# A change to a kernel

A Trainium2 kernel in raw Bass. Each change is traced through the code before it is run; then its result is given, and at the end why.

## The inputs

From the reference program:

~~~python
kernel_name = 'mk_gps_d2_gnn_r8_1a3e74'
~~~

The reference program's inputs, by name, type and shape:

~~~text
x: float32 [6250, 256]
src: int32 [200000]
dst: int32 [200000]
edge_weight: float32 [200000]
L0_gnn_Wq: float32 [256, 25]
L0_gnn_bq: float32 [25]
L0_gnn_Wk: float32 [256, 25]
L0_gnn_bk: float32 [25]
L0_mix_Wqkv: float32 [768, 256]
L0_mix_ln1_g: float32 [256]
L0_mix_ln1_b: float32 [256]
L0_mix_W1: float32 [256, 256]
L0_mix_b1: float32 [256]
L0_mix_W2: float32 [256, 256]
L0_mix_b2: float32 [256]
L0_mix_ln2_g: float32 [256]
L0_mix_ln2_b: float32 [256]
L0_ffn_attention_mask: float32 [8, 1, 1, 512]
L0_ffn_wr: float32 [256, 1]
L0_ffn_br: float32 [1]
L0_ffn_w1: float32 [256, 1024]
L0_ffn_b1: float32 [1024]
L0_ffn_w2: float32 [1024, 256]
L0_ffn_b2: float32 [256]
L1_gnn_W: float32 [256, 256]
L1_gnn_b: float32 [256]
L1_mix_Wq: float32 [256, 256]
L1_mix_Wk: float32 [256, 256]
L1_mix_Wv: float32 [256, 256]
L1_mix_Wm: float32 [256, 256]
L1_mix_W1: float32 [512, 512]
L1_mix_W2: float32 [512, 256]
L1_mix_g1: float32 [256]
L1_mix_b1: float32 [256]
L1_mix_g2: float32 [256]
L1_mix_b2: float32 [256]
L1_ffn_Wr: float32 [256, 8]
L1_ffn_br: float32 [8]
L1_ffn_W1: float32 [8, 256, 512]
L1_ffn_b1: float32 [8, 512]
L1_ffn_W2: float32 [8, 512, 256]
L1_ffn_b2: float32 [8, 256]
L1_ffn_gamma: float32 [256]
L1_ffn_beta: float32 [256]
~~~

## The kernel

This version passes the check below. Parts that the changes do not touch are left out, as marked.

~~~python
import concourse.bass as bass
from concourse import mybir
from contextlib import ExitStack
import numpy as np
F32 = mybir.dt.float32
I32 = mybir.dt.int32
BF16 = mybir.dt.bfloat16
U16 = mybir.dt.uint16
ALU = mybir.AluOpType
ACT = mybir.ActivationFunctionType
AX = mybir.AxisListType
P = 128
N, D, E = 6250, 256, 200000
KF = D // P
B = 125
NB = N // B
CH = 2
NC = NB // CH
TOK = CH * B
# ... lines 20 to 23 left out
EC = EP // P
# ... lines 25 to 32 left out
LN_EPS, ATT_EPS = 1e-5, 1e-6
TOPK = N // 2 - 1
SLOT = 17
# ... lines 36 to 38 left out
R, R_DVE = 5, 3
class Steps:
    def __init__(self, eng, sem):
        self.eng, self.sem, self.base, self.n = eng, sem, 0, 0
# ... lines 43 to 46 left out
    def mark(self, ins):
        ins.then_inc(self.sem, 1)
        self.n += 1
    def all(self):
        self.eng.wait_ge(self.sem, self.base + self.n)
# ... lines 52 to 55 left out
    def __init__(self, eng, times, steps=None, per=0):
        self.eng, self.times, self.steps, self.per = eng, times, steps, per
# ... lines 58 to 71 left out
def gps_kernel(nc, A, out):
    ctx = ExitStack()
    phase_sems = []
    def sem(name):
        held = nc.semaphore(name)
        phase_sems.append((held, held.__enter__()))
        return phase_sems[-1][1]
    def pool_dma_sem(name):
        return ctx.enter_context(nc.semaphore(name))
    def end_phase():
        with nc.Block() as block:
            @block.sync
            def _(sp):
                for _, s in phase_sems:
                    sp.sem_clear(s)
        while phase_sems:
            phase_sems.pop()[0].__exit__(None, None, None)
    def sb(c, name, shape, dt=F32):
        return c.enter_context(nc.sbuf_tensor(name, shape, dt))
    def pb(c, name, shape=(P, 512), dt=F32):
        return c.enter_context(nc.psum_tensor(name, list(shape), dt))
    def one(ap):
        return ap.rearrange("p a n -> p (a n)")
    def rows(dram):
        return dram.rearrange("(b p) d -> p b d", p=B)
    table0 = nc.dram_tensor("table0", [N, D + SMALL], F32).ap()
    table1 = nc.dram_tensor("table1", [N, D], F32).ap()
# ... lines 99 to 101 left out
    with ctx:
        ident = sb(ctx, "ident", [P, P])
        ones = sb(ctx, "ones", [P, P])
# ... lines 105 to 118 left out
        X = sb(ctx, "X", [B, NB, D])
        room = sb(ctx, "room", [P, NB, D])
        U = room[0:B, :, :]
# ... lines 122 to 134 left out
        cls, base, pace = piece(NB + 1), piece(NB + 1), piece(2)
        class Places:
            def __init__(self, dve, steps, blk, base, pos, posi, first, n):
                self.dve, self.st, self.cols, self.n = dve, steps, slice(first, first + n), n
                self.blk, self.base, self.pos, self.posi = blk, base, pos, posi
# ... lines 140 to 208 left out
                loaded = [sem(f"head_loaded_{n}") for n in ("dst", "src", "wgt")]
# ... lines 210 to 364 left out
                    def _(sp):
                        with sp.If(sp.value_load(fallen[0:1, 0:1], min_val=0, max_val=EP) > 0):
                            sp.wait_ge(pos_done, 1)
                            sp.dma_start(spill_pos[0], blki[:, :]).then_inc(stored, 16)
                            sp.wait_ge(stored, 16)
                            mv.sp(sp)
                    @block.gpsimd
                    def _(pool):
                        with pool.If(pool.value_load(fallen[0:1, 0:1], min_val=0, max_val=EP) > 0):
                            mv.pool(pool)
        class Mover:
            def __init__(self, name, which, at, turns, sent, before):
                self.which, self.at, self.turns = which, at, turns
                self.sent, self.before = sent, before
                if turns:
                    self.filled = [sem(f"{name}_filled{h}") for h in range(2)]
                    self.settled = sem(name + "_settled")
# ... lines 382 to 405 left out
        def mover(name, turns):
            mv = Mover(name, 1, moved[0], turns, sent, 8 * moved[0])
            moved[0] += 2 * SLOT * turns
            return mv
        def layer_norm(name, src, dst, affine=None, into=None, plus=None, turns=0):
            with ExitStack() as c:
                stats = sb(c, name + "_stats", [B, NB, 6])
                mean = sb(c, name + "_mean", [B, NB])
                half = sb(c, name + "_half", [B, NB])
                var = sb(c, name + "_var", [B, NB])
                rstd = sb(c, name + "_rstd", [B, NB])
                gain = sb(c, name + "_gain", [B, D])
                offset = sb(c, name + "_offset", [B, D])
                shift = sb(c, name + "_shift", [B, NB])
                own, var_done, sd_done, loaded, plus_done, shift_done, scaled = (
                    sem(name + x) for x in ("_own", "_var", "_sd", "_loaded", "_plus", "_shift", "_scaled"))
                mv = mover(name, turns)
                with nc.Block() as block:
                    @block.sync
                    def _(sp):
                        if affine:
                            sp.dma_start(gain[:, :], affine[0].partition_broadcast(B)).then_inc(loaded, 16)
                            sp.dma_start(offset[:, :], affine[1].partition_broadcast(B)).then_inc(loaded, 16)
                        mv.sp(sp)
# ... lines 430 to 445 left out
                    def _(act):
                        act.wait_ge(var_done, 1)
                        act.activation(rstd[:, :], var[:, :], ACT.Sqrt, bias=eps[0:B, 0:1]).then_inc(sd_done, 1)
                        if not affine:
                            act.wait_ge(shift_done, 1)
                            with loop(act, NB // R) as t:
                                for i in range(R_DVE, R):
                                    r = bass.ds(t * R + i, 1)
                                    act.activation(one(dst[0:B, r, :]), one(src[0:B, r, :]), ACT.Identity, bias=shift[:, r], scale=rstd[:, r])
                    @block.vector
                    def _(dve):
# ... lines 457 to 468 left out
                        dve.scalar_tensor_tensor(var[:, :], var[:, :], 1.0 / D, half[:, :], ALU.mult, ALU.add).then_inc(var_done, 1)
                        dve.wait_ge(sd_done, 1)
                        st(dve.reciprocal(rstd[:, :], rstd[:, :]))
                        if affine:
                            dve.wait_ge(loaded, 32)
                            with loop(dve, NB // R, st, R) as t:
# ... lines 475 to 479 left out
                                for i in range(R):
                                    r = bass.ds(t * R + i, 1)
                                    s = one(src[0:B, r, :])
                                    dve.scalar_tensor_tensor(s, s, rstd[:, r], offset[:, :], ALU.mult, ALU.add).then_inc(scaled, 1)
                        else:
                            dve.scalar_tensor_tensor(shift[:, :], mean[:, :], -1.0, rstd[:, :], ALU.mult, ALU.mult).then_inc(shift_done, 1)
                            with loop(dve, NB // R) as t:
                                for i in range(R_DVE):
# ... lines 488 to 493 stand in the diff
            xT = sb(c, name + "_xT", [P, n_src * KF, TOK])
            psT = [pb(c, f"{name}_psT{i}") for i in range(n_src)]
            staged, turned, xT_done = (sem(name + x) for x in ("_staged", "_turned", "_xT"))
            def stage_rows(act, k):
                for i, src in enumerate(srcs):
                    act.wait_ge(turned, k)
                    act.activation(stage[:, i, :, :], src[0:B, bass.ds(k * CH, CH), :], ACT.Copy).then_inc(staged, 1)
# ... lines 501 to 519 left out
            def act_chunks(act, rest):
                def chunk(k, end):
                    act.wait_ge(turned, k + 1)
                    for i in range(n_src):
                        act.activation(xT[:, i * KF:(i + 1) * KF, :].rearrange("p f t -> p (f t)"),
                                       psT[i][:, 0:KF * TOK], ACT.Copy).then_inc(xT_done, 1)
# ... lines 526 to 528 left out
                stage_rows(act, 0)
                with loop(act, NC - 1) as k:
# ... lines 531 to 537 stand in the diff
                w1 = [sb(c, f"{name}_w1_{e}", [P, nk, width]) for e in range(len(experts))]
                w2 = [sb(c, f"{name}_w2_{e}", [P, nf, D]) for e in range(len(experts))]
                b1 = [sb(c, f"{name}_b1_{e}", [P, nf]) for e in range(len(experts))]
                b2 = [sb(c, f"{name}_b2_{e}", [B, D]) for e in range(len(experts))]
                hT = sb(c, name + "_hT", [P, len(experts) * nf, TOK])
                tmp = sb(c, name + "_tmp", [B, CH, D])
                psH = [pb(c, f"{name}_psH{i}") for i in range(2)]
                psY = [pb(c, f"{name}_psY{e}") for e in range(len(experts))]
# ... lines 546 to 551 stand in the diff
                    def _(sp):
                        for e, w in enumerate(experts):
                            for dst, src in ((w1[e][:, :, :], w[0]), (b1[e][:, :], w[1]), (w2[e][:, :, :], w[2]), (b2[e][:, :], w[3])):
# ... lines 555 to 562 stand in the diff
                    @block.tensor
                    def _(pe):
                        pe.wait_ge(loaded, n_loads)
# ... lines 566 to 574 left out
                        def second(k):
                            pe.wait_ge(fin, k)
# ... lines 577 to 586 left out
                    def _(act):
                        act.wait_ge(loaded, n_loads)
# ... lines 589 to 595 left out
                    @block.vector
                    def _(dve):
# ... lines 598 to 612 stand in the diff
                with nc.Block() as block:
# ... lines 614 to 629 stand in the diff
                                for f in range(KF):
                                    last = pe.matmul(psY[0:B, b * D:(b + 1) * D], xT[:, f, b * B:(b + 1) * B], w[:, f, :],
# ... lines 632 to 635 left out
                    def _(act):
                        act_chunks(act, lambda k: None)
# ... lines 638 to 648 stand in the diff
                wkv = sb(c, name + "_wkv", [P, KF, 2 * D])
# ... lines 650 to 655 left out
                if edge:
# ... lines 657 to 660 left out
                    q_all = flat[:, 0:NB * SMALL].rearrange("p (b n) -> p b n", n=SMALL)
# ... lines 662 to 667 stand in the diff
                pos_own, pos_done = sem(name + "_pos_own"), sem(name + "_positions")
                qk_mm, qk_done, low_done = sem(name + "_qk_mm"), sem(name + "_qk"), sem(name + "_low")
                with nc.Block() as block:
                    @block.sync
                    def _(sp):
                        sp.dma_start(wkv[:, :, :], wkv_dram).then_inc(loaded, 16)
                        if edge:
# ... lines 675 to 691 stand in the diff
                    @block.tensor
                    def _(pe):
                        pe.wait_ge(loaded, n_loads)
                        pe.wait_ge(setup, 1)
                        def first(k):
# ... lines 697 to 701 left out
                            if edge:
                                for b in range(CH):
                                    o = psQ[0:B, b * 64:b * 64 + 2 * SMALL]
                                    pe.matmul(o, ones[0:1, 0:B], bqk[:, :], start=True, stop=False)
                                    for f in range(KF):
                                        pe.matmul(o, xT[:, f, b * B:(b + 1) * B], wqk[:, f, :], start=False, stop=(f == KF - 1))
                                for f in range(KF):
# ... lines 709 to 720 stand in the diff
                                                     v_sb[:, b, f, :], start=(b == 0), stop=(b == CH - 1))
# ... lines 722 to 724 left out
                    def _(act):
                        act.wait_ge(loaded, n_loads)
                        act.wait_ge(setup, 1)
                        def rest(k):
                            act.wait_ge(low_done, k + 1)
                            for b in range(CH):
                                act.activation(v_sb[:, b, :, 0:P], psKV[b][0:B, D:2 * D].rearrange("p (f d) -> p f d", f=KF),
                                               ACT.Copy).then_inc(v_done, 1)
                            act.activation(e_sb[:, :, :], e_sb[:, :, :], ACT.Exp).then_inc(e_done, 1)
                            if edge:
                                act.wait_ge(qk_mm, k + 1)
                                q = psQ[0:B, 0:64 * CH].rearrange("p (b n) -> p b n", b=CH)
                                act.activation(q_all[:, bass.ds(k * CH, CH), :], q[:, :, 0:SMALL], ACT.Tanh).then_inc(qk_done, 1)
# ... lines 738 to 744 stand in the diff
                        dve.memset(kvd[:, :, :], 0.0)
                        st(dve.memset(kva[:, :], 0.0))
                        dve.memset(v_sb[:, :, :, P:P + 1], 1.0).then_inc(setup, 1)
# ... lines 748 to 764 left out
                        dve.wait_ge(a_done, NC)
# ... lines 766 to 770 left out
                        if edge:
                            dve.wait_ge(qk_done, 3 * NC)
                            st(dve.tensor_tensor(k_all[:, :, :], k_all[:, :, :], q_all[:, :, :], ALU.mult))
# ... lines 774 to 786 stand in the diff
                    sem(name + x) for x in ("_loaded", "_q_mm", "_low", "_e", "_q", "_m_mm", "_fin", "_own"))
                mv = mover(name, turns)
                with nc.Block() as block:
# ... lines 790 to 802 stand in the diff
                                    last = pe.matmul(psQ[f][:, 0:TOK], wq[:, j, f * P:(f + 1) * P], xT[:, j, :],
                                                     start=(j == 0), stop=(j == KF - 1))
                            last.then_inc(q_mm, 1)
                        def second(k):
                            pe.wait_ge(q_done, k + 1)
                            pe.wait_ge(fin, k)
# ... lines 809 to 815 left out
                    def _(act):
                        def rest(k):
                            act.wait_ge(low_done, k + 1)
                            act.activation(e_sb[:, :, :], e_sb[:, :, :], ACT.Exp).then_inc(e_done, 1)
                        act_chunks(act, rest)
# ... lines 821 to 827 stand in the diff
                            last.then_inc(low_done, 1)
# ... lines 829 to 839 left out
                            for b in range(CH):
                                u = one(U[:, bass.ds(k * CH + b, 1), :])
# ... lines 842 to 851 stand in the diff
                "p (r s w) -> p r s w", r=RING, s=SUB)
            rows_t = XN[:, :, :].rearrange("p b d -> p (b d)")[:, 0:RING * SUB * width].rearrange(
                "p (r s w) -> p r s w", r=RING, s=SUB)
            rec_v = rec_d[which].rearrange("(g p s) w -> g p (s w)", p=P, s=SUB)
            group_ready = [sem(f"{name}_group{s}") for s in range(RING)]
            rec_ready = [sem(f"{name}_rec{s}") for s in range(RING)]
            got = [pool_dma_sem(f"{name}_got{s}") for s in range(RING)]
            arrived, used, settled = (sem(f"{name}_{x}") for x in ("arrived", "used", "settled"))
# ... lines 860 to 918 left out
        def edge_softmax(edge):
# ... lines 920 to 922 left out
            with ExitStack() as c:
# ... lines 924 to 951 left out
                    def _(dve):
                        dve.tensor_copy(U[:, :, :], XN[0:B, :, :])
                with nc.Block() as block:
                    @block.sync
                    def _(sp):
                        sp_part(sp)
                    @block.gpsimd
                    def _(pool):
                        pool_part(pool)
# ... lines 961 to 1051 left out
                    def _(dve):
# ... lines 1053 to 1078 left out
                        def add(t, s):
                            d = s % 2
                            b = dve.value_load(step_blk[0][0:1, bass.ds(step(t, s), 1)], min_val=0, max_val=NB - 1)
                            lb, ub = l[:, bass.ds(b, 1)], one(U[:, bass.ds(b, 1), :])
# ... lines 1083 to 1109 left out
        def edge_sums():
            name = "gcn"
            with ExitStack() as c:
# ... lines 1113 to 1116 left out
                rec_free = [sem(f"{name}_rec_free{s}") for s in range(RING)]
                rows_t, rec_ready, arrived, used, sp_part, pool_part, group_of, step_records, slot_of = edge_walk(
                    name, 1, table1, D, rec_t, rec_free)
# ... lines 1120 to 1129 stand in the diff
                    @block.gpsimd
                    def _(pool):
                        pool_part(pool)
                    @block.scalar
                    def _(act):
                        with loop(act, NS // RING) as t:
                            for s in range(RING):
                                step_records(act, t, s)
# ... lines 1138 to 1152 left out
                    def _(dve):
# ... lines 1154 to 1164 left out
                        def body(t, s):
                            d = s % 2
# ... lines 1167 to 1173 stand in the diff
                        weights(0, 0)
                        each_step(dve, st, RING, body)
        def route_rows(selw, turns):
            name = "topk"
            with ExitStack() as c:
# ... lines 1179 to 1190 left out
                loaded, own, cnt_done, sum_done, eq_done, rank_done = (
                    sem(f"{name}_{x}") for x in ("loaded", "own", "cnt", "sum", "eq", "rank"))
                mv = mover(name, turns)
# ... lines 1194 to 1196 left out
                    def _(sp):
                        sp.dma_start(wr[:, :], A["L0_ffn_wr"].partition_broadcast(B)).then_inc(loaded, 16)
                        sp.dma_start(br[:, :], A["L0_ffn_br"].partition_broadcast(B)).then_inc(loaded, 16)
                        mv.sp(sp)
                    @block.gpsimd
                    def _(pool):
                        mv.pool(pool)
                    @block.tensor
                    def _(pe):
                        with loop(pe, BITS + 2) as i:
                            pe.wait_ge(cnt_done, i + 1)
                            pe.matmul(ps[0:B, 0:1], ones[0:B, 0:B], cnt[:, :], start=True, stop=True).then_inc(sum_done, 1)
                        pe.wait_ge(eq_done, 1)
                        pe.matmul(ps[0:B, 64:64 + NB], lower[0:B, 0:B], eq[:, :], start=True, stop=True)
                        pe.matmul(ps[0:B, 128:128 + NB], ones[0:B, 0:B], eq[:, :], start=True, stop=True).then_inc(rank_done, 1)
# ... lines 1212 to 1253 left out
        def route_experts(topi, topw):
# ... lines 1255 to 1257 left out
            with ExitStack() as c:
# ... lines 1259 to 1265 left out
                loaded, own, col_done, mean_mm, mT_done, lg_mm, to_exp, exp_done, w_done, w_mm = (
                    sem(f"{name}_{x}") for x in ("loaded", "own", "col", "mean_mm", "mT", "lg_mm", "to_exp", "exp", "w", "w_mm"))
                with nc.Block() as block:
                    @block.sync
                    def _(sp):
                        sp.dma_start(wr[:, :, :], A["L1_ffn_Wr"]).then_inc(loaded, 16)
                        sp.dma_start(br[:, :], A["L1_ffn_br"]).then_inc(loaded, 16)
# ... lines 1273 to 1286 left out
                    def _(act):
                        for i in range(3):
                            act.wait_ge(to_exp, i + 1)
                            k = n_e if i < 2 else 2
                            act.activation(ex[:, 0:k], lg[:, 0:k], ACT.Exp).then_inc(exp_done, 1)
                    @block.vector
                    def _(dve):
# ... lines 1294 to 1318 left out
                        dve.wait_ge(w_mm, 1)
                        dve.tensor_copy(topw[:, :], ps3[0:B, 0:2])
        sort_edges()
        end_phase()
# ... lines 1323 to 1335 stand in the diff
                    "wqk": A["L0_gnn_Wqk"], "bqk": A["L0_gnn_bqk"], "bk": A["L0_gnn_bk"]}
# ... lines 1337 to 1350 stand in the diff
            own = sem("gat_end")
            mv = mover("gat_end", 0)
            with nc.Block() as block:
                @block.sync
                def _(sp):
                    mv.sp(sp)
                @block.gpsimd
                def _(pool):
                    mv.pool(pool)
                @block.vector
                def _(dve):
                    st = Steps(dve, own)
                    st(dve.reciprocal(edge["l"][:, :], edge["l"][:, :]))
                    with loop(dve, NB // R, st, R) as t:
                        for i in range(R):
                            r = bass.ds(t * R + i, 1)
                            st.mark(dve.scalar_tensor_tensor(one(X[:, r, :]), one(U[:, r, :]), edge["l"][:, r], one(X[:, r, :]), ALU.mult, ALU.add))
            end_phase()
        layer_norm("ln_d", X, XN, turns=2)
        end_phase()
        with ExitStack() as c0:
# ... lines 1372 to 1410 stand in the diff
        topi = sb(ctx, "topi", [1, 8], mybir.dt.uint32)
        topw = sb(ctx, "topw", [B, 2])
        route_experts(topi, topw)
        end_phase()
        bb = sb(ctx, "expert_bias", [B, D])
        held = {}
        def expert(name, shape):
            def load(sp, e):
                if e not in held:
# ... lines 1420 to 1447 stand in the diff
        return np.ascontiguousarray(w.reshape(-1, P, w.shape[-1]).transpose(1, 0, 2))
# ... lines 1449 to 1480 left out
def kernel(**inputs):
# ... lines 1482 to 1485 left out
    A = {n: nc.dram_tensor("in_" + n, v.shape, mybir.dt.from_np(v.dtype), kind="ExternalInput").ap() for n, v in arrays.items()}
# ... lines 1487 to 1490 left out
~~~

## The check

Each version is built for the chip and then run in the instruction-level simulator with its race detector on. The run must end, and the outputs must be finite and agree with the reference within bounds. A version can fail by a data race, a semaphore race, a deadlock, NaN or inf, wrong values, a read of memory that it has not written, or a refusal by the build. The simulator fills memory that was never written with NaN and refuses most reads of bytes that still belong to an earlier tile.

## Change 1, to the kernel above

~~~diff
--- before.py
+++ after.py
@@ -488,6 +488,35 @@
                                     r = bass.ds(t * R + i, 1)
                                     dve.tensor_scalar(one(dst[0:B, r, :]), one(src[0:B, r, :]), mean[:, r], rstd[:, r],
                                                       ALU.subtract, ALU.mult)
+        class RowNorm:
+            PER = 2 * CH + 14
+            def __init__(self, c, name):
+                self.stats = sb(c, name + "_stats", [B, CH, 6])
+                self.mv = sb(c, name + "_mv", [B, CH, 2])
+                self.var, self.sq = sb(c, name + "_var", [B, CH]), sb(c, name + "_sq", [B, CH])
+                self.half, self.guess = sb(c, name + "_half", [B, CH], I32), sb(c, name + "_guess", [B, CH], I32)
+                self.pace = sb(c, name + "_pace", [B, 2])
+                self.r = self.guess[:, :].bitcast(F32)
+            def of(self, dve, st, rows_of):
+                st.mark(dve.tensor_copy(self.pace[:, 0:1], ones[0:B, 0:1]))
+                for b in range(CH):
+                    st.mark(dve.bn_stats(self.stats[:, b, :], rows_of(b)))
+                st.all()
+                st.mark(dve.tensor_copy(self.pace[:, 1:2], ones[0:B, 0:1]))
+                for b in range(CH):
+                    st.mark(dve.bn_aggr(self.mv[:, b, :], self.stats[:, b, :]))
+                st.all()
+                st(dve.tensor_scalar(self.var[:, :], self.mv[:, :, 1], LN_EPS, None, ALU.add))
+                st(dve.tensor_scalar(self.half[:, :], self.var[:, :].bitcast(I32), 1, None, ALU.logical_shift_right))
+                st(dve.tensor_scalar(self.guess[:, :], self.half[:, :], -1.0, float(0x5f3759df), ALU.mult, ALU.add))
+                for _ in range(3):
+                    st(dve.scalar_tensor_tensor(self.sq[:, :], self.r, -0.5, self.r, ALU.mult, ALU.mult))
+                    st(dve.tensor_tensor(self.sq[:, :], self.sq[:, :], self.var[:, :], ALU.mult))
+                    st(dve.scalar_tensor_tensor(self.r, self.sq[:, :], 1.5, self.r, ALU.add, ALU.mult))
+            def mean(self, b):
+                return self.mv[:, b, 0:1]
+            def rstd(self, b):
+                return self.guess[:, b:b + 1].bitcast(F32)
         def transposed(c, name, srcs):
             n_src = len(srcs)
             stage = sb(c, name + "_stage", [B, n_src, CH, D])
@@ -531,7 +560,7 @@
                     chunk(k, False)
                 chunk(NC - 1, True)
             return xT, pe_chunks, act_chunks
-        def mlp(name, srcs, experts, width, func, per, final, setup=None, turns=0):
+        def mlp(name, srcs, experts, width, func, per, final, setup=None, turns=0, extra=(), store=None):
             nk, nf = KF * len(srcs), width // P
             with ExitStack() as c:
                 xT, pe_chunks, act_chunks = transposed(c, name, srcs)
@@ -546,6 +575,9 @@
                 loaded, h_mm, h_done, y_mm, fin, own = (
                     sem(name + x) for x in ("_loaded", "_h_mm", "_h", "_y_mm", "_fin", "_own"))
                 total = len(experts) * nf
+                done = sem(name + "_done")
+                norm = RowNorm(c, name + "_norm")
+                held_rows = [sb(c, f"{name}_row{i}", [B, D]) for i in range(len(extra))]
                 mv = mover(name, turns)
                 with nc.Block() as block:
                     @block.sync
@@ -555,8 +587,12 @@
                                 if src is not None:
                                     src = src(sp, e) if callable(src) else src
                                     sp.dma_start(dst, src).then_inc(loaded, 16)
+                        for dst, src in zip(held_rows, extra):
+                            sp.dma_start(dst[:, :], src.partition_broadcast(B)).then_inc(loaded, 16)
                         mv.sp(sp)
-                    n_loads = 16 * sum(x is not None for w in experts for x in w)
+                        if store:
+                            store(sp, done)
+                    n_loads = 16 * (len(extra) + sum(x is not None for w in experts for x in w))
                     @block.gpsimd
                     def _(pool):
                         mv.pool(pool)
@@ -598,15 +634,18 @@
                         st = Steps(dve, own)
                         dve.wait_ge(loaded, n_loads)
                         if setup:
-                            setup(dve, st, b2)
+                            setup(dve, st, b2, held_rows)
                         with loop(dve, NC, st, per) as k:
+                            dve.wait_ge(done, k)
                             dve.wait_ge(y_mm, k + 1)
-                            final(dve, st, k, [p[0:B, :].rearrange("p (b d) -> p b d", b=CH) for p in psY], b2, tmp).then_inc(fin, 1)
-        def linear(name, src, w_dram, bias, per, final, turns=0):
+                            last = final(dve, st, k, [p[0:B, :].rearrange("p (b d) -> p b d", b=CH) for p in psY], b2, tmp, fin, norm, held_rows)
+                            last.then_inc(done, 1)
+        def linear_norm(name, src, w_dram, affine, turns=0):
             with ExitStack() as c:
                 xT, pe_chunks, act_chunks = transposed(c, name, [src])
                 w = sb(c, name + "_w", [P, KF, D])
-                b2 = sb(c, name + "_b", [B, D])
+                gain, offset = sb(c, name + "_gain", [B, D]), sb(c, name + "_offset", [B, D])
+                norm = RowNorm(c, name + "_norm")
                 psY = pb(c, name + "_psY")
                 loaded, y_mm, fin, own = (sem(name + x) for x in ("_loaded", "_y_mm", "_fin", "_own"))
                 mv = mover(name, turns)
@@ -614,16 +653,15 @@
                     @block.sync
                     def _(sp):
                         sp.dma_start(w[:, :, :], w_dram).then_inc(loaded, 16)
-                        if bias is not None:
-                            sp.dma_start(b2[:, :], bias.partition_broadcast(B)).then_inc(loaded, 16)
+                        sp.dma_start(gain[:, :], affine[0].partition_broadcast(B)).then_inc(loaded, 16)
+                        sp.dma_start(offset[:, :], affine[1].partition_broadcast(B)).then_inc(loaded, 16)
                         mv.sp(sp)
-                    n_loads = 32 if bias is not None else 16
                     @block.gpsimd
                     def _(pool):
                         mv.pool(pool)
                     @block.tensor
                     def _(pe):
-                        pe.wait_ge(loaded, n_loads)
+                        pe.wait_ge(loaded, 48)
                         def first(k):
                             pe.wait_ge(fin, k)
                             for b in range(CH):
@@ -638,11 +676,22 @@
                     @block.vector
                     def _(dve):
                         st = Steps(dve, own)
-                        dve.wait_ge(loaded, n_loads)
-                        with loop(dve, NC, st, per) as k:
+                        dve.wait_ge(loaded, 48)
+                        with loop(dve, NC, st, norm.PER + 2 * CH - 1) as k:
                             dve.wait_ge(y_mm, k + 1)
-                            final(dve, st, k, psY[0:B, :].rearrange("p (b d) -> p b d", b=CH), b2).then_inc(fin, 1)
-        def attention_sums(c0, name, wkv_dram, edge=None, table=None, turns=0):
+                            norm.of(dve, st, lambda b: psY[0:B, b * D:(b + 1) * D])
+                            for b in range(CH):
+                                last = dve.scalar_tensor_tensor(one(U[:, bass.ds(k * CH + b, 1), :]), psY[0:B, b * D:(b + 1) * D], norm.mean(b),
+                                                                gain[:, :], ALU.subtract, ALU.mult)
+                                if b < CH - 1:
+                                    st.mark(last)
+                            last.then_inc(fin, 1)
+                            dve.wait_ge(fin, k + 1)
+                            for b in range(CH):
+                                u = one(U[:, bass.ds(k * CH + b, 1), :])
+                                st.mark(dve.scalar_tensor_tensor(u, u, norm.rstd(b), offset[:, :], ALU.mult, ALU.add))
+                            st.all()
+        def attention_sums(c0, name, wkv_dram, edge=None, table=None, turns=0, proj=None):
             kvd = sb(c0, name + "_kvd", [P, KF, P + HH])
             with ExitStack() as c:
                 xT, pe_chunks, act_chunks = transposed(c, name, [XN])
@@ -662,6 +711,11 @@
                     k_all = flat[:, NB * SMALL:2 * NB * SMALL].rearrange("p (b n) -> p b n", n=SMALL)
                     psQ = pb(c, name + "_psQ")
                     psK = pb(c, name + "_psK")
+                if proj is not None:
+                    wp = sb(c, name + "_wp", [P, KF, D])
+                    prod = sb(c, name + "_prod", [B, CH, D])
+                    psW = pb(c, name + "_psW")
+                    w_mm, w_out, w_stored = (sem(name + x) for x in ("_w_mm", "_w_out", "_w_stored"))
                 loaded, kv_mm, e_done, k_done, v_done, a_mm, a_done, own, stored, setup = (
                     sem(name + x) for x in ("_loaded", "_kv_mm", "_e", "_k", "_v", "_a_mm", "_a", "_own", "_stored", "_setup"))
                 mv = mover(name, turns)
@@ -675,17 +729,21 @@
                             sp.dma_start(wqk[:, :, :], edge["wqk"]).then_inc(loaded, 16)
                             sp.dma_start(bqk[:, :], edge["bqk"]).then_inc(loaded, 16)
                             sp.dma_start(bk[:, :], edge["bk"]).then_inc(loaded, 16)
-                        for i in range(5):
-                            n = NB // 5
-                            sp.dma_start(rows(table)[:, i * n:(i + 1) * n, 0:D], XN[0:B, i * n:(i + 1) * n, :]).then_inc(stored, 16)
+                        if proj is not None:
+                            sp.dma_start(wp[:, :, :], proj).then_inc(loaded, 16)
+                        else:
+                            for i in range(5):
+                                n = NB // 5
+                                sp.dma_start(rows(table)[:, i * n:(i + 1) * n, 0:D], XN[0:B, i * n:(i + 1) * n, :]).then_inc(stored, 16)
                         mv.sp(sp)
                         if edge:
                             sp.wait_ge(pos_done, 1)
                             sp.dma_start(spill_pos[1][:, HEAD_COLS:EC], posi[:, HEAD_COLS:EC]).then_inc(stored, 16)
                             sp.wait_ge(qk_done, 3 * NC)
                             sp.dma_start(rows(table)[:, :, D:D + SMALL], q_all[:, :, :]).then_inc(stored, 16)
-                        sp.wait_ge(stored, 16 * (7 if edge else 5))
-                    n_loads = 64 if edge else 16
+                        if edge:
+                            sp.wait_ge(stored, 112)
+                    n_loads = 64 if edge else 32
                     @block.gpsimd
                     def _(pool):
                         mv.pool(pool)
@@ -709,12 +767,21 @@
                                     last = pe.matmul(psK[0:SMALL, 0:TOK], wqk[:, f, SMALL:2 * SMALL], xT[:, f, :],
                                                      start=(f == 0), stop=(f == KF - 1))
                                 last.then_inc(qk_mm, 1)
+                            if proj is not None:
+                                pe.wait_ge(w_out, k)
+                                for b in range(CH):
+                                    for f in range(KF):
+                                        last = pe.matmul(psW[0:B, b * D:(b + 1) * D], xT[:, f, b * B:(b + 1) * B], wp[:, f, :],
+                                                         start=(f == 0), stop=(f == KF - 1))
+                                last.then_inc(w_mm, 1)
                         def second(k):
                             pe.wait_ge(k_done, k + 1)
                             pe.wait_ge(v_done, k * CH + CH)
                             pe.wait_ge(a_done, k)
                             if edge:
                                 pe.wait_ge(qk_done, 3 * k + 3)
+                            if proj is not None:
+                                pe.wait_ge(w_out, k + 1)
                             for f in range(KF):
                                 for b in range(CH):
                                     last = pe.matmul(psA[:, f * (P + 1):(f + 1) * (P + 1)], k_sb[:, b, f * P:(f + 1) * P],
@@ -738,7 +805,15 @@
                                 act.activation(k_all[:, bass.ds(k * CH, CH), :], q[:, :, SMALL:2 * SMALL], ACT.Copy).then_inc(qk_done, 1)
                                 act.activation(edge["kT"][:, bass.ds(k * CH, CH), :], psK[0:SMALL, 0:TOK].rearrange("p (b n) -> p b n", b=CH),
                                                ACT.Identity, bias=bk[:, 0:1]).then_inc(qk_done, 1)
+                            if proj is not None:
+                                act.wait_ge(w_mm, k + 1)
+                                act.wait_ge(w_stored, k * 16)
+                                act.activation(prod[:, :, :], psW[0:B, :].rearrange("p (b d) -> p b d", b=CH), ACT.Copy).then_inc(w_out, 1)
+                                act.wait_ge(w_out, k + 1)
+                                act.dma_start(rows(table)[:, bass.ds(k * CH, CH), :], prod[:, :, :]).then_inc(w_stored, 16)
                         act_chunks(act, rest)
+                        if proj is not None:
+                            act.wait_ge(w_stored, 16 * NC)
                     @block.vector
                     def _(dve):
                         st = Steps(dve, own)
@@ -774,13 +849,16 @@
                             dve.tensor_reduce(edge["m"][:, :], k_all[:, :, :], AX.X, ALU.add)
                             dve.memset(edge["l"][:, :], 1.0)
             return kvd
-        def attention_rows(name, wq_dram, kvd, residual, turns=0):
+        def attention_rows(name, wq_dram, kvd, affine=None, turns=0):
             with ExitStack() as c:
                 xT, pe_chunks, act_chunks = transposed(c, name, [XN])
                 wq = sb(c, name + "_wq", [P, KF, D])
                 e_sb = sb(c, name + "_e", [P, KF, TOK])
                 qT = sb(c, name + "_qT", [P, KF, TOK])
                 z = sb(c, name + "_z", [B, CH, HEADS])
+                if affine:
+                    gain, offset = sb(c, name + "_gain", [B, D]), sb(c, name + "_offset", [B, D])
+                    norm = RowNorm(c, name + "_norm")
                 psQ = [pb(c, f"{name}_psQ{i}") for i in range(KF)]
                 psM = [pb(c, f"{name}_psM{i}") for i in range(CH)]
                 loaded, q_mm, low_done, e_done, q_done, m_mm, fin, own = (
@@ -790,13 +868,17 @@
                     @block.sync
                     def _(sp):
                         sp.dma_start(wq[:, :, :], wq_dram).then_inc(loaded, 16)
+                        if affine:
+                            sp.dma_start(gain[:, :], affine[0].partition_broadcast(B)).then_inc(loaded, 16)
+                            sp.dma_start(offset[:, :], affine[1].partition_broadcast(B)).then_inc(loaded, 16)
                         mv.sp(sp)
+                    n_loads = 48 if affine else 16
                     @block.gpsimd
                     def _(pool):
                         mv.pool(pool)
                     @block.tensor
                     def _(pe):
-                        pe.wait_ge(loaded, 16)
+                        pe.wait_ge(loaded, n_loads)
                         def first(k):
                             for f in range(KF):
                                 for j in range(KF):
@@ -821,7 +903,8 @@
                     @block.vector
                     def _(dve):
                         st = Steps(dve, own)
-                        with loop(dve, NC, st, 2 + CH if residual else 2) as k:
+                        dve.wait_ge(loaded, n_loads)
+                        with loop(dve, NC, st, 2 + 3 * CH - 1 + norm.PER + 1 if affine else 2) as k:
                             dve.wait_ge(q_mm, k + 1)
                             for f in range(KF):
                                 last = dve.tensor_scalar(e_sb[:, f, :], psQ[f][:, 0:TOK], 0.0, None, ALU.min)
@@ -842,10 +925,23 @@
                                 n = dve.tensor_tensor(u.rearrange("p (f h d) -> p f h d", f=KF, h=HH),
                                                       msg[b][:, :, 0:P].rearrange("p f (h d) -> p f h d", h=HH),
                                                       z[:, b, :].rearrange("p (f h) -> p f h", f=KF).unsqueeze(3).broadcast_to([B, KF, HH, HD]), ALU.mult)
-                                if residual:
-                                    st(n)
-                                    n = dve.tensor_tensor(u, u, one(XN[0:B, bass.ds(k * CH + b, 1), :]), ALU.add)
+                                if b < CH - 1 and affine:
+                                    st.mark(n)
                             n.then_inc(fin, 1)
+                            if affine:
+                                dve.wait_ge(fin, k + 1)
+                                u = U[:, bass.ds(k * CH, CH), :]
+                                st.all()
+                                st(dve.tensor_tensor(u, u, XN[0:B, bass.ds(k * CH, CH), :], ALU.add))
+                                norm.of(dve, st, lambda b: one(U[:, bass.ds(k * CH + b, 1), :]))
+                                for b in range(CH):
+                                    u = one(U[:, bass.ds(k * CH + b, 1), :])
+                                    st.mark(dve.scalar_tensor_tensor(u, u, norm.mean(b), gain[:, :], ALU.subtract, ALU.mult))
+                                st.all()
+                                for b in range(CH):
+                                    u = one(U[:, bass.ds(k * CH + b, 1), :])
+                                    st.mark(dve.scalar_tensor_tensor(u, u, norm.rstd(b), offset[:, :], ALU.mult, ALU.add))
+                                st.all()
         def edge_walk(name, which, table, width, rec_t, rec_free):
             T = NG // RING
             rec_g = XN[:, :, :].rearrange("p b d -> p (b d)")[:, NB * D - RING * SUB * RW:NB * D].rearrange(
@@ -1120,10 +1216,6 @@
                 own = sem(name + "_own")
                 added = [sem(f"{name}_added{i}") for i in range(2)]
                 with nc.Block() as block:
-                    @block.vector
-                    def _(dve):
-                        dve.memset(U[:, :, :], 0.0)
-                with nc.Block() as block:
                     @block.sync
                     def _(sp):
                         sp_part(sp)
@@ -1167,7 +1259,7 @@
                             if near(t, s, 1):
                                 weights(*near(t, s, 1))
                             b = dve.value_load(step_blk[1][0:1, bass.ds(t * RING + s, 1)], min_val=0, max_val=NB - 1)
-                            ub = one(U[:, bass.ds(b, 1), :])
+                            ub = one(X[:, bass.ds(b, 1), :])
                             dve.wait_ge(used, t * RING + s + 1)
                             dve.wait_ge(added[1 - d], t * (RING // 2) + (s + 1) // 2)
                             dve.tensor_tensor(ub, ub, psE[d][0:B, 0:D], ALU.add).then_inc(added[d], 1)
@@ -1323,13 +1415,27 @@
         XN = sb(ctx, "XN", [P, NB, D])
         def blk(k, b):
             return bass.ds(k * CH + b, 1)
-        def bias_and_self(dve, st, k, ys, b2, tmp):
-            st(dve.tensor_tensor(tmp[:, :, :], ys[0], b2[0][:, :].unsqueeze(1).broadcast_to([B, CH, D]), ALU.add))
-            u = U[:, bass.ds(k * CH, CH), :]
-            return dve.tensor_tensor(u, u, tmp[:, :, :], ALU.add)
-        def plain(dve, st, k, ys, b2, tmp):
-            return dve.tensor_copy(U[:, bass.ds(k * CH, CH), :], ys[0])
-        layer_norm("ln_a", X, XN)
+        def scaled(dve, st, norm, dst, src_of, gain, offset, freed=None):
+            for b in range(CH):
+                last = dve.scalar_tensor_tensor(dst[:, b, :], src_of(b), norm.mean(b), gain[:, :], ALU.subtract, ALU.mult)
+                if b < CH - 1 or freed is None:
+                    st.mark(last)
+            if freed is not None:
+                last.then_inc(freed[0], 1)
+                dve.wait_ge(freed[0], freed[1])
+            st.all()
+            for b in range(CH):
+                st.mark(dve.scalar_tensor_tensor(dst[:, b, :], dst[:, b, :], norm.rstd(b), offset[:, :], ALU.mult, ALU.add))
+            st.all()
+        def twice_normed(dve, st, k, ys, b2, tmp, fin, norm, held):
+            dve.tensor_tensor(tmp[:, :, :], ys[0], b2[0][:, :].unsqueeze(1).broadcast_to([B, CH, D]), ALU.add).then_inc(fin, 1)
+            dve.wait_ge(fin, k + 1)
+            st(dve.tensor_tensor(tmp[:, :, :], tmp[:, :, :], U[:, bass.ds(k * CH, CH), :], ALU.add))
+            norm.of(dve, st, lambda b: tmp[:, b, :])
+            scaled(dve, st, norm, tmp, lambda b: tmp[:, b, :], held[0], held[1])
+            x = X[:, bass.ds(k * CH, CH), :]
+            return dve.tensor_tensor(x, x, tmp[:, :, :], ALU.add)
+        layer_norm("ln_a", X, XN, turns=1)
         end_phase()
         with ExitStack() as c0:
             edge = {"kT": sb(c0, "edge_kT", [SMALL, NB, B]), "m": sb(c0, "edge_m", [B, NB]), "l": sb(c0, "edge_l", [B, NB]),
@@ -1337,14 +1443,10 @@
             with ExitStack() as c1:
                 kvd = attention_sums(c1, "sums0", A["L0_mix_Wkv"], edge, table0, turns=6)
                 end_phase()
-                attention_rows("att0", A["L0_mix_Wq"], kvd, True, turns=3)
+                attention_rows("att0", A["L0_mix_Wq"], kvd, (A["L0_mix_ln1_g"], A["L0_mix_ln1_b"]), turns=4)
                 end_phase()
-            layer_norm("ln_b", U, U, affine=(A["L0_mix_ln1_g"], A["L0_mix_ln1_b"]), turns=0)
-            end_phase()
             mlp("mix0", [U], [(A["L0_mix_W1"], A["L0_mix_b1"], A["L0_mix_W2"], A["L0_mix_b2"].partition_broadcast(B))],
-                D, ACT.Gelu, 1, bias_and_self, turns=4)
-            end_phase()
-            layer_norm("ln_c", U, U, affine=(A["L0_mix_ln2_g"], A["L0_mix_ln2_b"]), into=X, turns=1)
+                D, ACT.Gelu, RowNorm.PER + 1 + 2 * CH, twice_normed, turns=5, extra=(A["L0_mix_ln2_g"], A["L0_mix_ln2_b"]))
             end_phase()
             edge_softmax(edge)
             end_phase()
@@ -1372,39 +1474,43 @@
             selw = sb(c0, "selw", [B, NB])
             route_rows(selw, turns=2)
             end_phase()
-            def weighted(dve, st, k, ys, b2, tmp):
-                st(dve.tensor_tensor(tmp[:, :, :], ys[0], b2[0][:, :].unsqueeze(1).broadcast_to([B, CH, D]), ALU.add))
+            def weighted(dve, st, k, ys, b2, tmp, fin, norm, held):
+                dve.tensor_tensor(tmp[:, :, :], ys[0], b2[0][:, :].unsqueeze(1).broadcast_to([B, CH, D]), ALU.add).then_inc(fin, 1)
+                dve.wait_ge(fin, k + 1)
                 for b in range(CH):
-                    st(dve.scalar_tensor_tensor(tmp[:, b, :], tmp[:, b, :], selw[:, blk(k, b)], one(XN[0:B, blk(k, b), :]), ALU.mult, ALU.add))
+                    st.mark(dve.scalar_tensor_tensor(tmp[:, b, :], tmp[:, b, :], selw[:, blk(k, b)], one(XN[0:B, blk(k, b), :]), ALU.mult, ALU.add))
+                st.all()
                 x = X[:, bass.ds(k * CH, CH), :]
-                return dve.tensor_tensor(x, x, tmp[:, :, :], ALU.add)
+                st(dve.tensor_tensor(x, x, tmp[:, :, :], ALU.add))
+                norm.of(dve, st, lambda b: one(X[:, blk(k, b), :]))
+                for b in range(CH):
+                    last = dve.tensor_scalar(one(XN[0:B, blk(k, b), :]), one(X[:, blk(k, b), :]), norm.mean(b), norm.rstd(b), ALU.subtract, ALU.mult)
+                    if b < CH - 1:
+                        st.mark(last)
+                return last
             mlp("ffn0", [XN], [(A["L0_ffn_w1"], A["L0_ffn_b1"], A["L0_ffn_w2"], A["L0_ffn_b2"].partition_broadcast(B))],
-                4 * D, ACT.Gelu_apprx_tanh, 1 + CH, weighted, turns=10)
+                4 * D, ACT.Gelu_apprx_tanh, RowNorm.PER + 2 * CH, weighted, turns=9)
             end_phase()
-        layer_norm("ln_e", X, XN, turns=1)
+        with ExitStack() as c1:
+            kvd = attention_sums(c1, "sums1", A["L1_mix_Wkv"], None, table1, turns=5, proj=A["L1_gnn_W"])
+            end_phase()
+            attention_rows("att1", A["L1_mix_Wq"], kvd, turns=3)
+            end_phase()
+        linear_norm("merge", U, A["L1_mix_Wm"], (A["L1_mix_g1"], A["L1_mix_b1"]), turns=3)
         end_phase()
-        with ExitStack() as c1:
-            kvd = attention_sums(c1, "sums1", A["L1_mix_Wkv"], None, table1, turns=4)
-            end_phase()
-            attention_rows("att1", A["L1_mix_Wq"], kvd, False, turns=3)
-            end_phase()
-        linear("merge", U, A["L1_mix_Wm"], None, 0, lambda dve, st, k, y, b: dve.tensor_copy(U[:, bass.ds(k * CH, CH), :], y),
-               turns=2)
-        end_phase()
-        layer_norm("ln_f", U, U, affine=(A["L1_mix_g1"], A["L1_mix_b1"]), turns=2)
-        end_phase()
-        mlp("mix1", [XN, U], [(A["L1_mix_W1"], None, A["L1_mix_W2"], None)], 2 * D, ACT.Relu, 0, plain, turns=6)
-        end_phase()
-        layer_norm("ln_g", U, U, affine=(A["L1_mix_g2"], A["L1_mix_b2"]), into=X, plus=XN, turns=0)
+        def bias_too(dve, st, b2, held):
+            st(dve.tensor_tensor(held[1][:, :], held[1][:, :], held[2][:, :], ALU.add))
+        def into_x(dve, st, k, ys, b2, tmp, fin, norm, held):
+            x = X[:, bass.ds(k * CH, CH), :]
+            norm.of(dve, st, lambda b: ys[0][:, b, :])
+            scaled(dve, st, norm, tmp, lambda b: ys[0][:, b, :], held[0], held[1], (fin, k + 1))
+            st(dve.tensor_tensor(x, x, XN[0:B, bass.ds(k * CH, CH), :], ALU.add))
+            return dve.tensor_tensor(x, x, tmp[:, :, :], ALU.add)
+        mlp("mix1", [XN, U], [(A["L1_mix_W1"], None, A["L1_mix_W2"], None)], 2 * D, ACT.Relu, RowNorm.PER + 2 * CH, into_x, turns=6,
+            setup=bias_too, extra=(A["L1_mix_g2"], A["L1_mix_b2"], A["L1_gnn_b"]))
         end_phase()
         assert moved[0] == EC, moved
         edge_sums()
-        end_phase()
-        def into_x(dve, st, k, y, b2):
-            x = X[:, bass.ds(k * CH, CH), :]
-            st(dve.tensor_tensor(x, x, y, ALU.add))
-            return dve.tensor_tensor(x, x, b2[:, :].unsqueeze(1).broadcast_to([B, CH, D]), ALU.add)
-        linear("gcn_w", U, A["L1_gnn_W"], A["L1_gnn_b"], 1, into_x)
         end_phase()
         layer_norm("ln_h", X, XN)
         end_phase()
@@ -1420,28 +1526,29 @@
                     held[e] = sp.value_load(topi[0:1, e:e + 1], min_val=0, max_val=7)
                 return shape(A[name][bass.ds(held[e], 1)])
             return load
-        def both_biases(dve, st, b2):
+        def both_biases(dve, st, b2, held):
             st(dve.tensor_scalar(bb[:, :], b2[0][:, :], topw[:, 0:1], None, ALU.mult))
             st(dve.scalar_tensor_tensor(bb[:, :], b2[1][:, :], topw[:, 1:2], bb[:, :], ALU.mult, ALU.add))
-        def mixed(dve, st, k, ys, b2, tmp):
-            xn, u = XN[0:B, bass.ds(k * CH, CH), :], U[:, bass.ds(k * CH, CH), :]
-            st(dve.scalar_tensor_tensor(tmp[:, :, :], ys[0], topw[:, 0:1], xn, ALU.mult, ALU.add))
-            st(dve.scalar_tensor_tensor(tmp[:, :, :], ys[1], topw[:, 1:2], tmp[:, :, :], ALU.mult, ALU.add))
-            return dve.tensor_tensor(u, tmp[:, :, :], bb[:, :].unsqueeze(1).broadcast_to([B, CH, D]), ALU.add)
+        def mixed(dve, st, k, ys, b2, tmp, fin, norm, held):
+            st(dve.scalar_tensor_tensor(tmp[:, :, :], ys[0], topw[:, 0:1], XN[0:B, bass.ds(k * CH, CH), :], ALU.mult, ALU.add))
+            dve.scalar_tensor_tensor(tmp[:, :, :], ys[1], topw[:, 1:2], tmp[:, :, :], ALU.mult, ALU.add).then_inc(fin, 1)
+            dve.wait_ge(fin, k + 1)
+            st(dve.tensor_tensor(tmp[:, :, :], tmp[:, :, :], bb[:, :].unsqueeze(1).broadcast_to([B, CH, D]), ALU.add))
+            norm.of(dve, st, lambda b: tmp[:, b, :])
+            scaled(dve, st, norm, tmp, lambda b: tmp[:, b, :], held[0], held[1])
+            x = X[:, bass.ds(k * CH, CH), :]
+            return dve.tensor_tensor(x, x, tmp[:, :, :], ALU.add)
+        s_out = pool_dma_sem("out_written")
+        def written(sp, done):
+            with loop(sp, NC) as k:
+                sp.wait_ge(done, k + 1)
+                sp.dma_start(rows(out)[:, bass.ds(k * CH, CH), :], X[:, bass.ds(k * CH, CH), :]).then_inc(s_out, 16)
+            sp.wait_ge(s_out, 16 * NC)
         spec = (expert("L1_ffn_W1", lambda a: a.rearrange("e p k f -> (e p) k f")), expert("L1_ffn_b1", lambda a: a.rearrange("e p f -> (e p) f")),
                 expert("L1_ffn_W2", lambda a: a.rearrange("e p f d -> (e p) f d")), expert("L1_ffn_b2", lambda a: a.rearrange("e d -> (e d)").partition_broadcast(B)))
-        mlp("ffn1", [XN], [spec, spec], 2 * D, ACT.Gelu, 2, mixed, setup=both_biases)
+        mlp("ffn1", [XN], [spec, spec], 2 * D, ACT.Gelu, RowNorm.PER + 2 + 2 * CH, mixed, setup=both_biases,
+            extra=(A["L1_ffn_gamma"], A["L1_ffn_beta"]), store=written)
         end_phase()
-        layer_norm("ln_i", U, U, affine=(A["L1_ffn_gamma"], A["L1_ffn_beta"]), into=X)
-        end_phase()
-        s_out = sem("out_written")
-        with nc.Block() as block:
-            @block.sync
-            def _(sp):
-                for i in range(5):
-                    n = NB // 5
-                    sp.dma_start(rows(out)[:, i * n:(i + 1) * n, :], X[:, i * n:(i + 1) * n, :]).then_inc(s_out, 16)
-                sp.wait_ge(s_out, 80)
 def lay_out(inputs):
     a = {k: np.asarray(v) for k, v in inputs.items()}
     def halves(w):
~~~

### Trace

1. Hunks in order.
 - `RowNorm`: small SBUF tiles plus DVE work per chunk on the `own` counter, `PER = 2 * CH + 14`.
 - `mlp`: `extra` rows, a `done` semaphore, `store`, and a new `final` signature.
 - `linear` becomes `linear_norm`, normalising into U.
 - `attention_sums`: `proj`, with `wp`, `prod`, bank `psW`, and `w_mm`, `w_out`, `w_stored`.
 - `attention_rows`: residual and affine norm fused on U.
 - `edge_sums`: U memset removed; it accumulates into X.
 - Driver: ln_b, ln_c, ln_e, ln_f, ln_g, gcn_w, ln_i and the output block go. Turns are redistributed and the output is stored from inside `ffn1`.

2. Do the step counts match `per`? `of` marks 1+2, then 1+2, then 3, then 3·3 = 9: 18, and `PER` is 4+14 = 18.
 - `twice_normed`: 1+18+4 = 23, given `PER + 1 + 2 * CH` = 23.
 - `weighted`: 2+1+18+1 = 22, given 22.
 - `into_x`: 18, then `scaled` with `freed` 1+2, then 1 = 22, given 22.
 - `mixed`: 1+1+18+4 = 24, given 24.
 - `linear_norm`: 18+1+2 = 21, given 18+4-1.
 - `attention_rows` affine: 2+1+1+18+4 = 26, given 2+6-1+18+1 = 26. Without affine the conditional yields 2, and `norm` is not evaluated.
 All agree.

3. `RowNorm` arithmetic: is the rsqrt sound? `half` is the variance's bits shifted right by one, and `guess` is half·(-1)+0x5f3759df. Integers near 5e8 pass through fp32, which the Trainium skill calls exact only below 2^24, so the guess is off by some tens of bit units. Against a mantissa of 2^23 that is harmless to a seed. Each round forms -0.5·r·r, times var, plus 1.5, times r, which is Newton's step; three rounds give near fp32 accuracy. `var` includes `LN_EPS`, so a zero row stays finite. Every dependent instruction goes through `st(...)` or follows `st.all()`. `bn_stats` over 256 columns writes 6 values, as the tile in `layer_norm` is shaped, and `bn_aggr` gives mean and variance into `mv`. All new tiles start at partition 0, so no two inputs start in different quadrants.

4. `mlp` buffers: can chunk k+1 overwrite `tmp` while chunk k's last instruction reads it? The loop opens with `dve.wait_ge(done, k)`, and `last.then_inc(done, 1)` sits on that reader. Trip 0 waits 0, trip 1 waits 1, trip 24 waits 24. The PSUM side: `pe.wait_ge(fin, k)` in `second`. In `twice_normed` and `weighted` the only reader of `ys` increments `fin`. In `mixed` the second does, after a waited first. In `into_x` the statistics are waited, block 0's read is marked, and block 1's read increments. DVE is FIFO, and block 0's `st.all()` comes later, so does `fin` cover block 0's PSUM read? The earlier `attention_rows` also leaves block 0 unmarked; but the ground here is the Trainium skill's statement that VectorE's queue is strict FIFO, with an instruction not starting until the previous one's pipe empties. Block 0 therefore finishes before block 1 reports completion.

5. `linear_norm` has no `st.all()` between the first and second passes over `u`. For k=0, b=0: written by the marked instruction; then `dve.wait_ge(fin, k + 1)` on b=1's completion, then read. This is a read after a write with a semaphore from a later DVE instruction in between. By the same FIFO argument, b=1's completion follows b=0's. The trailing `st.all()` closes the trip. ACT stages U chunk k before PE produces y for k, and `y_mm` precedes the DVE write, so in-place U is ordered.

6. `attention_rows` affine: b=0 marked, b=1 increments `fin`; `wait_ge(fin, k + 1)` and `st.all()` precede adding XN. `gain` and `offset` are guarded by the added `dve.wait_ge(loaded, n_loads)` at 48; three DMAs give 48. XN is only read.

7. `attention_sums` with `proj`: deadlock or race? PE `first(k)` waits `w_out` ≥ k, writes 512 fp32 of one bank, and increments `w_mm` to k+1. The two halves open `start` in sequence, the first group being complete before the second clears bits. ACT `rest(k)` waits `w_mm` k+1 and `w_stored` 16k, copies to `prod`, waits its own `w_out`, then issues the DMA. Trip 0: 0, then 1. Trip 24: `w_stored` ≥ 384, then a final 400. Only one DMA is ever in flight on `w_stored`, so partial counts cannot mix. `second(k)` waits `w_out` k+1, which needs only `first(k)` and ACT's earlier work: no cycle in the printed lines, as `low_done` and `v_done` precede it. `n_loads` = 32 matches `wkv` and `wp`. For `edge`, five table stores, the position spill and the q store make 7·16 = 112.

8. Values: table1 now holds XN·W, so edge sums yield the aggregation times W, and adding into X directly is linear-equivalent. The bias enters through `held[1] + held[2]` in `bias_too`; XN is added in `into_x`, replacing `plus=XN`. The `ln_e` result is written by `weighted` into XN chunk k after `one(XN...)` was read and waited. ACT's staging of chunk k precedes `y_mm`, and later chunks are disjoint. In `edge_sums`, `edge_walk` reuses XN only after mix1's block ends, and X is fully written by then. Removing the memset is consistent, because U is no longer summed into.

9. Output: SP waits `done` ≥ k+1 and sends X chunk k, while DVE goes on to chunk k+1, which is disjoint. Several DMAs share `s_out`, but the only wait is 400, the full total. No partial count is used.

10. Space and banks: `psW` replaces nothing but coexists only without `psQ`/`psK`, so the bank count falls below the edge case's. SBUF growth is 2 KiB of rows in mix0 and in ffn1, 3 KiB in mix1, 2 KiB of gain and offset in att0 and 1 KiB more in merge, plus small tiles; sums1 adds 4 KiB without `kT`. The total cannot be formed, and growth is small.

11. Mover turns. Before: 6+3+4+1+2+2+10+1+4+3+2+2+6 = 46. After: 1+6+4+5+2+2+9+5+3+3+6 = 46, so the `moved[0] == EC` assertion holds. A subtler question: positions from `HEAD_COLS` on are spilled in `sums0` only after `pos_done`, while `mv.sp(sp)` comes first. ln_a and sums0 together now consume 7·34 = 238 columns rather than 204. Is `HEAD_COLS` at least 238? Its definition and `Mover`'s body are left out, so this stays open rather than counted as a fault.

12. Weighing: counts, semaphore values and dataflow all agree in the printed lines. The riskiest printed access is the second pass in `linear_norm`, closed by `dve.wait_ge(fin, k + 1)`; the riskiest unseen one is the head column count. No printed fault remains, so the forecast is a pass.

Verdict before the run: it passes the check (chance of passing: 66 in 100).

### Result

The version passed the check. It also gave the right result on a Trainium2 chip.

## Why change 1 passed

A near version failed with a data race:

~~~text
RaceCondition: Single-core race (core 0)
WRITE(mix0_tmp) without proper synchronization with prior op READ(mix0_tmp) which is DVE instruction #1657, but this WRITE is only synchronized with DVE instructions through #1656.
Prior Instruction I-2522 : DVE TensorTensor out=[dt.float32@X_set:R[DVE_tmp_2523][[12800, 125], [1, 512]]] in=[dt.float32@X_set:R[DVE_tmp_2523][[12800, 125], [1, 512]], dt.float32@mix0_tmp_set:[[512, 125], [1, 512]]] op=AluOpType.add  update:S[mix0_done]++1
[cut]
~~~

From that version to this one:

~~~diff
--- before.py
+++ after.py
@@ -637,4 +637,5 @@
                             setup(dve, st, b2, held_rows)
                         with loop(dve, NC, st, per) as k:
+                            dve.wait_ge(done, k)
                             dve.wait_ge(y_mm, k + 1)
                             last = final(dve, st, k, [p[0:B, :].rearrange("p (b d) -> p b d", b=CH) for p in psY], b2, tmp, fin, norm, held_rows)
~~~

The easiest place to break is `tmp` in `mlp`. In the earlier kernel the chunk's last instruction carried `.then_inc(fin, 1)`. The printed `pe.wait_ge(fin, k)` in `second` made the next `y_mm`, and so DVE's next write of `tmp`, follow it. Now `twice_normed` increments `fin` at its first `tensor_tensor`, once PSUM is read. That chain no longer covers the closing add `dve.tensor_tensor(x, x, tmp[:, :, :], ALU.add)`, which increments only `done`. The last `st.all()` in `scaled` comes before that add.

The added `dve.wait_ge(done, k)` orders the add before chunk k+1 writes `tmp`. The near version differs by exactly that line. Its message names the pair: I-2522, the add reading `mix0_tmp` with `update:S[mix0_done]++1`, is DVE #1657, while the new write is synchronized only through #1656.

The deciding rule is the checker's, from the message: a VectorE write after an earlier VectorE compute instruction's read of the same bytes needs a wait or an explicit drain that covers the read. No run of the near version on a chip is shown, so whether it does harm there stays open.

The trace in hindsight. The forecast was right. Step 4 decided it: it paired `dve.wait_ge(done, k)`, waits 0, 1 and 24, with `last.then_inc(done, 1)` on the last reader. The near version had that increment, as its message shows, and lacked only the wait. One ground there is false: "an instruction not starting until the previous one's pipe empties". The Trainium skill says that a next op that is not held starts earlier, and that the drain is no visibility fence. Step 5 leans on the same ground with "By the same FIFO argument". Step 12 ranked the second pass in `linear_norm` riskiest; the near run points to `tmp`. The step counts (18, 23, 22, 22, 24, 21, 26), turns of 46 and 46, and 112, 384 and 400 recount. The base 2 in step 6's loop and step 11's `HEAD_COLS` rest on left-out lines; the pass settles that doubt for this run.

To carry over. When a semaphore's increment is moved earlier so that one buffer is freed sooner, check whether the same semaphore also ordered the reuse of another buffer read by later instructions, here `tmp` after `fin` moved, and find the wait that now covers its last reader.
